# A change to a kernel

A Trainium2 kernel in raw Bass. Each change is traced through the code before it is run; then its result is given, and at the end why.

## The inputs

From the reference program:

~~~python
kernel_name = 'mk_seq_preln_d1_jaxref_r4_c6da50'
_drawn_inputs = setup_inputs
def setup_inputs(seed: int=0):
    np.random.seed(seed)
    _w = jnp.asarray
    def _L0_attn_setup():
        import jax, jax.numpy as jnp
        import numpy as np
        B, T, D = (4, 1024, 256)
        HD = 64
        H = D // HD
        C = 64
        key = jax.random.key(seed)
        k1, k2, k3 = jax.random.split(key, 3)
        out = jax.random.normal(k1, (B, T, D), jnp.float32)
        W_write = jax.random.normal(k2, (D, D), jnp.float32) * 0.03
        W_read = jax.random.normal(k3, (D, D), jnp.float32) * 0.03
        decay = jnp.full((H,), 4.6, jnp.float32)
        log_alpha = jnp.log(jnp.full((H,), 0.03, jnp.float32))
        return {'out': out, 'W_write': W_write, 'W_read': W_read, 'decay': decay, 'log_alpha': log_alpha}
    _L0_attn_in = _L0_attn_setup()
    def _L0_ffn_setup():
        import jax, jax.numpy as jnp
        import numpy as np
        NUM_EXPERTS = 8
        TOP_K = 2
        key = jax.random.key(seed)
        ks = jax.random.split(key, 6)
        B, S, D, F = (2, 512, 256, 1024)
        E = NUM_EXPERTS
        sd = 1.0 / np.sqrt(D)
        sf = 1.0 / np.sqrt(F)
        return {'x': jax.random.normal(ks[0], (B, S, D), dtype=jnp.float32), 'gate_w': jax.random.normal(ks[1], (E, D), dtype=jnp.float32) * sd, 'w1': jax.random.uniform(ks[2], (F, E, D), dtype=jnp.float32, minval=-sd, maxval=sd), 'b1': jax.random.uniform(ks[3], (E, F), dtype=jnp.float32, minval=-sd, maxval=sd), 'w2': jax.random.uniform(ks[4], (D, E, F), dtype=jnp.float32, minval=-sf, maxval=sf), 'b2': jax.random.uniform(ks[5], (E, D), dtype=jnp.float32, minval=-sf, maxval=sf)}
    _L0_ffn_in = _L0_ffn_setup()
    _d = {'L0_attn_out': _L0_attn_in['out'], 'L0_attn_W_write': _L0_attn_in['W_write'], 'L0_attn_W_read': _L0_attn_in['W_read'], 'L0_attn_decay': _L0_attn_in['decay'], 'L0_attn_log_alpha': _L0_attn_in['log_alpha'], 'L0_ffn_gate_w': _L0_ffn_in['gate_w'], 'L0_ffn_w1': _L0_ffn_in['w1'], 'L0_ffn_b1': _L0_ffn_in['b1'], 'L0_ffn_w2': _L0_ffn_in['w2'], 'L0_ffn_b2': _L0_ffn_in['b2']}
    _x0 = _d['L0_attn_out']
    _d['L0_attn_out'] = jax.random.normal(jax.random.fold_in(jax.random.key(seed), 1), (2, 2048, 256), dtype=_x0.dtype)
    del _x0
    return _d
def setup_inputs(seed=0):
    import zlib
    import numpy as np
    out = dict(_drawn_inputs(seed))
    spreads = {'L0_attn_decay': (4.599999904632568, 0.2), 'L0_attn_log_alpha': (-3.5065579414367676, 0.2)}
    factors = {'L0_ffn_b1': 8.0, 'L0_ffn_b2': 8.0}
    for name, (base, spread) in spreads.items():
        noise = np.random.default_rng([zlib.crc32(name.encode()), seed]).standard_normal(out[name].shape)
        drawn = base * np.exp(spread * noise) if base else spread * noise
        out[name] = jnp.asarray(drawn.astype(out[name].dtype))
    for name, factor in factors.items():
        out[name] = (out[name] * factor).astype(out[name].dtype)
    return out
~~~

## The kernel

This version passes the check below. Parts that the changes do not touch are left out, as marked.

~~~python
from contextlib import ExitStack
import numpy as np
import concourse.bass as bass
from concourse import mybir
F32 = mybir.dt.float32
F16 = mybir.dt.float16
BF16 = mybir.dt.bfloat16
I32 = mybir.dt.int32
U32 = mybir.dt.uint32
ALU = mybir.AluOpType
ACT = mybir.ActivationFunctionType
AX = mybir.AxisListType
P = 128
B, T, D = 2, 2048, 256
H, HD = 4, 64
E, F = 8, 1024
KD = D // P
MF = F // P
NCH = T // P
# ... lines 20 to 30 left out
WSCALE = 64.0
# ... lines 32 to 34 left out
HIGH_LOW = ((0, 0), (0, 1), (1, 0))
# ... lines 36 to 44 left out
UNIT = [sum(2 if w else 1 for w in WIDE[:i]) for i in range(NT + 1)]
# ... lines 46 to 80 left out
def build(nc, x, w_write, w_read, decay, log_alpha, gate_w, experts, b1, b2, const, out):
    with ExitStack() as ctx:
        def sb(name, shape, dt=F32):
            return ctx.enter_context(nc.sbuf_tensor(name, shape, dt))
        def sem(name):
            return ctx.enter_context(nc.semaphore(name))
        sent = nc.dram_tensor("sent_rows", (E * CAP, ROW), F32, kind="Internal").ap()
        x_rows = x.rearrange("b t d -> (b t) d")
        weights = sb("weights", [P, (NPIECE + 1) * PIECE])
        halves = weights[:].bitcast(F16)
        consts = sb("consts", [P, NCONST])
        def const_of(name, rows=P):
            a, w = CONST[name]
            return consts[0:rows, a:a + w]
        ident = const_of("ident")
# ... lines 96 to 104 stand in the diff
        alphas = sb("alphas", [P, H + KD])
        decayM = sb("decayM", [P, 2, KD, P])
# ... lines 107 to 113 stand in the diff
        zcol = sb("zcol", [P, B * KD, 1])
        base = sb("base", [P, E])
        token_i = sb("token_i", [P, 2 * NCH], I32)
        pad = sb("pad", [P, 2, ROW])
        tab = sb("tab", [P, 4 * E + 9 * NF])
        cmp, cmp2, cmp3 = (sb(n, [P, E * TOK // HALF]) for n in ("cmp", "cmp2", "cmp3"))
        tab_i = sb("tab_i", [P, 2 * NT], I32)
        tile_row_i = tab_i[:, 0:NT]
        tile_exp_i = tab_i[:, NT:2 * NT]
        tile_in = sb("tile_in", [P, 8, E + 1])
        b1_cur = sb("b1_cur", [P, 2, MF])
        gate_cur = sb("gate_cur", [P, 8])
        tileT = sb("tileT", [P, KD * TILE])
        ARENA = 13144
        arena = sb("arena", [P, ARENA])
        at = [0]
        def carve(words):
            a = at[0]
            at[0] += words
            assert at[0] <= ARENA, at[0]
            return arena[:, a:a + words]
        xt = carve(2 * 2 * D).rearrange("p (s b d) -> p s b d", s=2, b=2)
        xn = carve(2 * 2 * D).rearrange("p (s b d) -> p s b d", s=2, b=2)
        xnT = carve(2 * 2 * KD * (P + 1)).bitcast(F16).rearrange("p (h s b k t) -> p h s b k t", h=2, s=2, b=2, k=KD)
        keys = carve(2 * 2 * D).rearrange("p (s b d) -> p s b d", s=2, b=2)
        queries = carve(2 * 2 * D).rearrange("p (s b k t) -> p s b k t", s=2, b=2, k=KD)
        vals = carve(2 * D).rearrange("p (b d) -> p b d", b=2)
        scores = carve(2 * H * P).rearrange("p (b s k t) -> p b s k t", b=2, s=2, k=KD)
# ... lines 142 to 153 stand in the diff
        turned = carve(2 * 2 * KD * TILE // 2).bitcast(F16).rearrange("p (s h k t) -> p s h k t", s=2, h=2, k=KD)
        b2_cur = carve(2 * D).rearrange("p (s d) -> p s d", s=2)
        act = carve(2 * 2 * TILE).rearrange("p (s w) -> p s w", s=2)
        h_hi = carve(4 * TILE).bitcast(F16).rearrange("p (s w) -> p s w", s=4)
        h_lo = carve(4 * TILE).bitcast(F16).rearrange("p (s w) -> p s w", s=4)
        yout = carve(4 * D).rearrange("p (s d) -> p s d", s=4)
        assert at[0] <= end_early
        zrow = arena[:, end_one:end_one + 2 * D]
        assert end_one + 2 * D <= ARENA
        small_at = [0]
        tiny = sb("tiny", [P, 188])
# ... lines 165 to 186 left out
        pick = sb("pick", [P, B, 2, E])
        picked = sb("picked", [P, B, 2, E])
        mask = sb("mask", [P, B, E], BF16)
        psum = ctx.enter_context(nc.psum_tensor("psum", [P, 8, 512], F32))
# ... lines 191 to 198 left out
        ps_read = psum[:, 5, :].rearrange("p (b k t) -> p b k t", b=2, k=KD)
        ps_state = psum[:, 6, 0:B * KD * HD].rearrange("p (b k i) -> p b k i", b=2, k=KD)
        ps_proj = psum[:, 7, :].rearrange("p (b d) -> p b d", b=2)
        ps_h = psum[:, 3:5, :]
        ps_y = [psum[:, bank, :].rearrange("p (l d) -> p l d", l=2) for bank in (0, 2, 5, 6)]
# ... lines 204 to 209 stand in the diff
        setup_pool = sem("setup_pool")
        x_in = [sem(f"x_in{s}") for s in range(2)]
        w_in = [sem(f"w_in{s}") for s in range(4)]
        row_out = [sem(f"row_out{s}") for s in range(ROWS)]
        x1_out = [sem(f"x1_out{s}") for s in range(2)]
        zrow_out = sem("zrow_out")
# ... lines 216 to 222 stand in the diff
            "picked_done", "slot_i_done", "base_done", "gates_done", "token_done", "whi_done", "wlo_done")}
        early_done = sem("early_done")
        wide_done = sem("wide_done")
        half_done = sem("half_done")
        table_step = sem("table_step")
        pad_out = sem("pad_out")
        b2_in = [sem(f"b2_in{s}") for s in range(2)]
        tile_ld = [sem(f"tile_ld{s}") for s in range(4)]
        rows_ld = [sem(f"rows_ld{s}") for s in range(2)]
        S2 = {n: sem(n) for n in ("turned_done", "thi_done", "tlo_done", "prep_done", "h_ps", "act_done", "hhi_done", "split_done", "l2_done", "ylow_done", "ybias_done",
                                  "yout_done")}
        added = sem("added")
        block = ctx.enter_context(nc.Block())
        def active(n, lag):
            return 0 <= n - lag < NCH
        def reached(eng, name, n):
            if n >= 0:
                eng.wait_ge(S[name], n + 1)
# ... lines 241 to 253 left out
        def res_of(n):
            a = (n % 4) * (B * D)
            return res[:, a:a + B * D].rearrange("p (b d) -> p b d", b=B)
        def both(rows, n):
            return rows[0:B * T, :].rearrange("(b t) d -> t b d", b=B)[n * P:(n + 1) * P]
        def splits(n):
            if n < FIRST or n >= NCH:
                return []
            done = 3 * min(n - FIRST, TRIPLES) + 2 * max(n - FIRST - TRIPLES, 0)
            return list(range(done, done + (3 if n < FIRST + TRIPLES else 2)))
# ... lines 264 to 280 left out
        def _(sp):
            def load_x(n, par):
                reached(sp, "res_done", n - 2)
                reached(sp, "xn_done", n - 2)
                sp.dma_start(xt[:, par], both(x_rows, n)).then_inc(x_in[par], 16)
# ... lines 286 to 293 stand in the diff
                reached(sp, "wlo_done", j - 4)
                o = (j + 1) * PIECE
                sp.dma_start(weights[:, o:o + PIECE], experts[j]).then_inc(w_in[j % 4], 16)
            def step(n):
                par = n % 2
                if active(n + 1, 0) and n > 0:
                    load_x(n + 1, 1 - par)
                for j in splits(n + 1):
                    load_piece(j)
                if n in (4, 5):
                    sp.wait_ge(setup_dve, 18)
                    for e in range((n - 4) * E // 2, (n - 3) * E // 2):
                        sp.dma_start(sent[e * CAP:e * CAP + TILE, :].rearrange("(p c) w -> p (c w)", c=2),
                                     pad[:].rearrange("p c w -> p (c w)")).then_inc(pad_out, 16)
                    if n == 5:
                        sp.wait_ge(setup_pool, 3)
                        sp.dma_start(out[TOK:TOK + TILE, :].rearrange("(p c) d -> p (c d)", c=2),
                                     zrow).then_inc(zrow_out, 16)
                if n == NCH + 1:
                    sp.wait_ge(early_done, 1)
                    for m in range(NCH - LAG - ROWS, NCH - LAG):
                        scattered(sp, m)
                    for name in ("res_done", "xT_ps"):
                        reached(sp, name, NCH - 1)
                    reached(sp, "keys_done", NCH - 2)
                    load_rows(0)
                    load_rows(1)
                if active(n, 3):
# ... lines 322 to 325 left out
                    sp.dma_start(both(out, m), res_of(m)).then_inc(x1_out[1 - par], 16)
            def load_rows(i):
# ... lines 328 to 334 left out
                added_unit(sp, UNIT[i + 1] - 9)
                for c, u in enumerate(units(i)):
                    sp.dma_start(tile_in[:, u % 8], sent[bass.ds(r + c * P, P), D:ROW]).then_inc(tile_ld[i % 4], 16)
            def load_bias(i):
                came(sp, "ybias_done", UNIT[max(i - 1, 0)] - 1)
                e = sp.value_load(tile_exp_i[0:1, i:i + 1], min_val=0, max_val=E - 1)
                sp.dma_start(b2_cur[:, i % 2], b2[bass.ds(e, 1), :].to_broadcast([P, D])).then_inc(b2_in[i % 2], 16)
            stage_one(step, 0)
            step(NCH + 2)
            for name in ("val_ps", "score_ps"):
                reached(sp, name, NCH - 1)
            load_bias(0)
            for i in range(2, NT):
                if i == NE:
                    sp.wait_ge(wide_done, 1)
                    for m in range(NCH - ROWS, NCH):
                        scattered(sp, m)
                    sp.wait_ge(pad_out, 16 * E)
                if i == NE + 1:
                    sp.wait_ge(half_done, 1)
                load_rows(i)
                load_bias(i - 1)
            load_bias(NT - 1)
        @block.gpsimd
        def _(pool):
# ... lines 360 to 367 stand in the diff
            pool.wait_ge(setup_pool, 1)
            def step(n):
                par = n % 2
                if active(n, 5):
                    m = n - 5
                    if m == 0:
                        pool.wait_ge(setup_dve, 18)
# ... lines 375 to 377 left out
                for lag, moments, ve, rs, shift, got, mid, end, last, used, ago in (
# ... lines 379 to 382 left out
                    if active(n, lag):
# ... lines 384 to 386 left out
                        pool.tensor_scalar(ve, moments[:, :, 1], EPS, None, ALU.add)
                        pool.tensor_scalar(shift, moments[:, :, 0], -1.0, None, ALU.mult).then_inc(S[mid], 1)
# ... lines 389 to 391 left out
                        pool.tensor_tensor(shift, shift, rs, ALU.mult).then_inc(S[last], 1)
                if active(n, 0):
                    pool.tensor_scalar(gain1[par], rs1[par], 1.0, None, ALU.add).then_inc(S["gain1_done"], 1)
# ... lines 395 to 407 left out
            def add(i):
# ... lines 409 to 416 left out
                for u in units(i):
                    came(pool, "yout_done", u)
                    at_u = tile_in[:, u % 8, E:E + 1].bitcast(I32)
                    pool.indirect_dma_start(
                        out=out, out_offset=bass.IndirectOffsetOnAxis(ap=at_u, axis=0),
                        in_=yout[:, u % 4], in_offset=None, compute_op=ALU.add).then_inc(added, 16)
# ... lines 423 to 426 left out
        def _(a):
            for src, dst in ((decay, gam), (log_alpha, alphas)):
                a.dma_start(dst[:, 0:H], src.rearrange("(a h) -> a h", a=1).to_broadcast([P, H])).then_inc(decay_in, 16)
            a.wait_ge(decay_in, 32)
            a.activation(gam[:], gam[:], ACT.Exp, scale=-1.0).then_inc(setup_act, 1)
            a.wait_ge(setup_dve, 3)
# ... lines 433 to 436 left out
            a.wait_ge(setup_dve, 7)
# ... lines 438 to 440 left out
            a.activation(decayC[:], lng[:, H:H + KD], ACT.Exp, scale=float(P)).then_inc(setup_act, 1)
# ... lines 442 to 446 left out
            def split_high(j):
                a.wait_ge(w_in[j % 4], 16 * (j // 4 + 1))
                reached(a, "wlo_done", j - 1)
                a.activation(halves[:, j * 2 * PIECE:j * 2 * PIECE + PIECE], weights[:, (j + 1) * PIECE:(j + 2) * PIECE],
                             ACT.Copy, scale=WSCALE).then_inc(S["whi_done"], 1)
            def normed_transposed(m):
                reached(a, "mT_ps", m)
                reached(a, "logit_ps", m - 1)
                a.activation(xmT.rearrange("p b k t -> p (b k t)"), ps_mT.rearrange("p b k t -> p (b k t)"),
                             ACT.Copy).then_inc(S["mT_done"], 1)
            def high_tile(i):
# ... lines 458 to 460 left out
                a.activation(turned[:, i % 2, 0, :, 0:n].rearrange("p k (g t) -> p k g t", t=SQ),
                             tileT[:, 0:KD * n].rearrange("p (g k t) -> p k g t", k=KD, t=SQ),
                             ACT.Copy).then_inc(S2["thi_done"], 1)
# ... lines 464 to 466 left out
            def normalise(m):
                reached(a, "shift2_done", m)
                if m < 2:
                    a.wait_ge(setup_dve, 14)
                scattered(a, m - ROWS)
                for b in range(B):
# ... lines 473 to 481 stand in the diff
                reached(a, "state_ps", m - 2)
                for h in range(H):
                    d = slice(h * HD, (h + 1) * HD)
                    last = a.activation(keys[:, s, :, d], xn[:, s, :, d], ACT.Copy,
                                        scale=decayK[:, h:h + 1])
                last.then_inc(S["keys_done"], 1)
            def chunk_values(m):
                reached(a, "val_ps", m)
                reached(a, "state_ps", m - 1)
                reached(a, "read_ps", m - 1)
                a.activation(vals, ps_val, ACT.Copy, scale=1.0 / WSCALE).then_inc(S["val_done"], 1)
# ... lines 493 to 499 left out
                                        bias=shift1[s][:, b:b + 1])
                last.then_inc(S["xn_done"], 1)
            def reads_high(m):
# ... lines 503 to 512 stand in the diff
                s = m % 2
                reached(a, "xT_ps", m)
                reached(a, "score_ps", m - 2)
                reached(a, "val_ps", m - 2)
                a.activation(xnT[:, 0, s, :, :, 0:P].rearrange("p b k t -> p (b k) t"),
                             ps_xT_of(m).rearrange("p b k t -> p (b k) t"), ACT.Copy).then_inc(S["xT_done"], 1)
            def last_column(m):
                if m < NCH:
                    reached(a, "xT_ps", m)
                reached(a, "read_ps", m - 3)
                s = (m - 1) % 2
                for k in range(KD):
                    src = zcol[:, 0:B] if m == NCH else ps_xT_of(m)[:, :, k, 0:1]
                    a.activation(queries[:, s, :, k, P - 1:P], src, ACT.Copy, scale=decayQ[:, k, P - 1:P])
                src = zcol[:] if m == NCH else ps_xT_of(m)[:, :, :, 0:1].rearrange("p b k t -> p (b k) t")
                a.activation(xnT[:, 0, s, :, :, P:P + 1].rearrange("p b k t -> p (b k) t"), src,
                             ACT.Copy).then_inc(S["xcol_done"], 1)
            def chunk_residual(m):
                s = m % 2
                reached(a, "gain1_done", m)
                loaded(a, x1_out[s], m - 4, s)
                for b in range(B):
                    last = a.activation(res_of(m)[:, b], xt[:, s, b], ACT.Identity, scale=gain1[s][:, b:b + 1],
# ... lines 536 to 551 stand in the diff
                    chunk_keys(n - 1)
                if active(n, 2):
# ... lines 554 to 563 stand in the diff
                    reads_high(n - 2)
                if active(n, 3):
                    normalise(n - 3)
            chunk_high(0)
            chunk_high(1)
# ... lines 569 to 577 left out
            def gelu(g):
# ... lines 579 to 582 left out
                if g == 0:
                    reached(a, "read_ps", NCH - 1)
                    reached(a, "state_ps", NCH - 2)
# ... lines 586 to 617 left out
        def _(v):
            v.memset(ones16[:], 1.0).then_inc(setup_dve, 1)
            def split_low(j):
                reached(v, "whi_done", j)
                v.scalar_tensor_tensor(out=halves[:, j * 2 * PIECE + PIECE:(j + 1) * 2 * PIECE],
                                       in0=weights[:, (j + 1) * PIECE:(j + 2) * PIECE], scalar=WSCALE,
                                       in1=halves[:, j * 2 * PIECE:j * 2 * PIECE + PIECE], op0=ALU.mult,
                                       op1=ALU.subtract).then_inc(S["wlo_done"], 1)
            def moments(n):
                reached(v, "stats1_done", n)
                reached(v, "ve1_done", n - 1)
                for b in range(B):
                    last = v.bn_aggr(moments1[:, b], stats1[:, b])
                last.then_inc(S["moments1_done"], 1)
            def largest(m):
# ... lines 633 to 637 left out
                v.tensor_tensor(shifted, logit, top[:, :, 0:1].to_broadcast([P, B, E]),
                                ALU.subtract).then_inc(S["shifted_done"], 1)
# ... lines 640 to 642 left out
            def choose(m):
# ... lines 644 to 649 left out
                v.tensor_tensor(mask[:], pick[:, :, 0], pick[:, :, 1], ALU.add).then_inc(S["mask_done"], 1)
            def weigh_gates(m):
                reached(v, "exp_done", m)
                v.tensor_reduce(esum, shifted, AX.X, ALU.add).then_inc(S["esum_done"], 1)
                reached(v, "mask_done", m)
                v.tensor_tensor(masked, shifted, mask[:], ALU.mult).then_inc(S["masked_done"], 1)
            def place(m):
                reached(v, "rank_ps", m)
                reached(v, "base_done", m - 1)
                v.tensor_tensor(slots, ps_rank, base[:].unsqueeze(1).to_broadcast([P, B, E]),
                                ALU.add).then_inc(S["slots_done"], 1)
# ... lines 661 to 663 left out
                v.tensor_tensor(base[:], ps_total, base[:], ALU.add).then_inc(S["base_done"], 1)
                v.tensor_tensor(picked[:], pick[:], slots.unsqueeze(2).to_broadcast([P, B, 2, E]),
                                ALU.mult).then_inc(S["picked_done"], 1)
# ... lines 667 to 669 left out
                v.tensor_tensor(row[:, m % ROWS, :, D:D + E], masked, rsum.unsqueeze(2).to_broadcast([P, B, E]),
                                ALU.mult).then_inc(S["gates_done"], 1)
                reached(v, "picked_done", m)
                with nc.allow_low_precision(reason="whole numbers below 2**24"):
                    v.tensor_reduce(slot_i[:, m % ROWS], picked[:].rearrange("p b k e -> p (b k) e"), AX.X,
                                    ALU.add).then_inc(S["slot_i_done"], 1)
# ... lines 676 to 683 stand in the diff
                for b in range(B):
                    last = v.bn_stats(stats2[:, b], res_of(m)[:, b])
                last.then_inc(S["stats2_done"], 1)
            def residual_moments(m):
# ... lines 688 to 692 left out
            def logits(m):
                reached(v, "logit_ps", m)
                reached(v, "top_at_done", m - 1)
                v.tensor_copy(logit, ps_logit).then_inc(S["logit_done"], 1)
            def chunk_stats(m):
                s = m % 2
                reached(v, "moments1_done", m - 1)
                loaded(v, x_in[s], m, s)
# ... lines 701 to 706 stand in the diff
                reached(v, "xcol_done", m - 1)
                last = v.tensor_tensor(xnT[:, 1, s, :, :, 0:P].rearrange("p b k t -> p (b k) t"),
                                       ps_xT_of(m).rearrange("p b k t -> p (b k) t"),
                                       xnT[:, 0, s, :, :, 0:P].rearrange("p b k t -> p (b k) t"),
                                       ALU.subtract)
                if m > 0:
                    last = v.tensor_tensor(xnT[:, 1, 1 - s, :, :, P:P + 1].rearrange("p b k t -> p (b k) t"),
                                           ps_xT_of(m)[:, :, :, 0:1].rearrange("p b k t -> p (b k) t"),
                                           xnT[:, 0, 1 - s, :, :, P:P + 1].rearrange("p b k t -> p (b k) t"),
                                           ALU.subtract)
                last.then_inc(S["xlo_done"], 1)
            def weigh_scores(m):
                reached(v, "score_ps", m)
                reached(v, "read_ps", m - 1)
                for b in range(B):
                    last = v.tensor_tensor(scores[:, b].rearrange("p s k t -> p s (k t)"), ps_score[:, :, b],
                                           decayM[:].rearrange("p s k t -> p s (k t)"), ALU.mult)
                last.then_inc(S["score_done"], 1)
            def chunk_queries(m):
                s = m % 2
                if m == 0:
                    v.wait_ge(setup_act, 6)
                reached(v, "read_ps", m - 2)
                for b in range(B):
# ... lines 731 to 750 stand in the diff
                    chunk_low(n - 1)
                if n == NCH + 1:
# ... lines 753 to 788 stand in the diff
                ins.then_inc(table_step, 1)
                v.wait_ge(table_step, count[0])
            tiles, ends, firsts, spare = (tab[:, i * E:(i + 1) * E] for i in range(4))
            t_shift, t_exp, t_begin, t_off, t_end, t_first, t_own, t_base, t_start = (
                tab[:, 4 * E + i * NF:4 * E + (i + 1) * NF] for i in range(9))
            def count_tiles(rows, steps, n):
# ... lines 795 to 797 left out
                link(v.tensor_reduce(tiles, c3, AX.X, ALU.add))
                c4 = cmp[:, 0:E * E].rearrange("p (e j) -> p e j", e=E)
                link(v.tensor_tensor(c4, tiles.unsqueeze(1).to_broadcast([P, E, E]),
                                     const_of("upto").rearrange("p (e j) -> p e j", e=E), ALU.mult))
                link(v.tensor_reduce(ends, c4, AX.X, ALU.add))
            def early():
                reached(v, "base_done", NCH - LAG - 1)
                link(v.scalar_tensor_tensor(out=spare, in0=base[:], scalar=float(1 - TILE), in1=const_of("region"),
                                            op0=ALU.add, op1=ALU.subtract))
                count_tiles(spare, "step", TOK // TILE)
                t = slice(0, NE)
# ... lines 809 to 812 left out
                v.tensor_reduce(t_exp[:, t], c5, AX.X, ALU.add)
                v.tensor_tensor(spare, ends, tiles, ALU.subtract)
# ... lines 815 to 907 left out
            def low_tile(i):
# ... lines 909 to 911 left out
                v.tensor_tensor(view(1), tileT[:, 0:KD * n].rearrange("p (g k t) -> p k g t", k=KD, t=SQ), view(0),
                                ALU.subtract).then_inc(S2["tlo_done"], 1)
            def split(g):
# ... lines 915 to 918 left out
                v.tensor_tensor(h_lo[:, g % 4], act[:, g % 2], h_hi[:, g % 4],
                                ALU.subtract).then_inc(S2["split_done"], 1)
            def finish(i):
# ... lines 922 to 924 left out
                for u in units(i):
                    v.scalar_tensor_tensor(out=yout[:, u % 4], in0=ps_y[u % 4][:, 1], scalar=1.0 / WSCALE,
                                           in1=b2_cur[:, i % 2], op0=ALU.mult,
                                           op1=ALU.add).then_inc(S2["ylow_done"], 1)
                for u in units(i):
                    came(v, "ylow_done", u)
                    v.scalar_tensor_tensor(out=yout[:, u % 4], in0=ps_y[u % 4][:, 0], scalar=1.0 / WSCALE,
                                           in1=yout[:, u % 4], op0=ALU.mult,
                                           op1=ALU.add).then_inc(S2["ybias_done"], 1)
            def setup():
                v.wait_ge(setup_act, 1)
                v.tensor_scalar(gam[:], gam[:], 1.0, None, ALU.add).then_inc(setup_dve, 1)
                v.wait_ge(setup_dve, 2)
                v.reciprocal(gam[:], gam[:]).then_inc(setup_dve, 1)
                for got, table in ((1, alphas), (2, lng)):
                    v.wait_ge(setup_act, got)
                    for side in range(2):
                        rows = slice(side * HD, (side + 1) * HD)
                        v.tensor_copy(table[rows, H:H + KD],
                                      table[rows, 0:H].rearrange("p (k s) -> p k s", s=2)[:, :, side]).then_inc(setup_dve, 1)
                v.wait_ge(const_in, 16)
                v.tensor_copy(base[:], const_of("region")).then_inc(setup_dve, 1)
                v.tensor_copy(token_i[:], const_of("token")).then_inc(setup_dve, 1)
                v.tensor_copy(before16[:], before).then_inc(setup_dve, 1)
                v.wait_ge(setup_pool, 4)
                for c in range(2):
                    a0 = CONST["padtoken"][0] + c
                    v.tensor_copy(pad[:, c, ROW - 1:ROW].bitcast(I32), consts[:, a0:a0 + 1]).then_inc(setup_dve, 1)
                v.wait_ge(setup_dve, 12)
            def first_normalise(m):
                s = m % 2
                reached(v, "shift1_done", m)
                for b in range(B):
                    last = v.tensor_scalar(xn[:, s, b], xt[:, s, b], rs1[s][:, b:b + 1], shift1[s][:, b:b + 1],
                                           ALU.mult, ALU.add)
                last.then_inc(S["xn_done"], 1)
            def first_residual(m):
                s = m % 2
                reached(v, "gain1_done", m)
                for b in range(B):
                    last = v.tensor_scalar(res_of(m)[:, b], xt[:, s, b], gain1[s][:, b:b + 1], shift1[s][:, b:b + 1],
# ... lines 966 to 979 stand in the diff
                for side in range(2):
# ... lines 981 to 989 stand in the diff
            moments(1)
            setup()
            first_normalise(0)
# ... lines 993 to 999 left out
            chunk_stats(2)
            moments(2)
            chunk_queries(0)
# ... lines 1003 to 1009 stand in the diff
            residual_stats(NCH - 1)
            residual_moments(NCH - 1)
            largest(m)
            choose(m)
            weigh_gates(m)
            place(m)
            logits(m + 1)
# ... lines 1017 to 1019 left out
            weigh_gates(m + 1)
# ... lines 1021 to 1023 left out
            logits(m + 2)
# ... lines 1025 to 1028 left out
            weigh_gates(m + 2)
# ... lines 1030 to 1055 left out
        def _(pe):
            three = [(k, x, w) for k in range(KD) for x, w in HIGH_LOW]
# ... lines 1058 to 1060 left out
            def turn_normed(m):
                reached(pe, "xm_done", m)
                reached(pe, "logit_done", m - 1)
                for b in range(B):
                    for k in range(KD):
                        last = pe.transpose(ps_mT[:, b, k], row[:, m % ROWS, b, k * P:(k + 1) * P], ident)
# ... lines 1067 to 1079 stand in the diff
                if m == 0:
                    pe.wait_ge(gate_in, 32)
                for b in range(B):
                    for k in range(KD):
                        last = pe.matmul(ps_logit[:, b], xmT[:, b, k], gateT[:, k], start=(k == 0),
                                         stop=(k == KD - 1))
                last.then_inc(S["logit_ps"], 1)
            def rank(m):
                reached(pe, "mask_done", m)
                if m == 0:
                    pe.wait_ge(setup_dve, 18)
                reached(pe, "x1_done", min(m + 2, NCH - 1))
# ... lines 1092 to 1094 left out
                pe.matmul(ps_rank[:, 1], ones16[:], mask[:, 0], start=False, stop=True, skip_group_check=True)
                pe.matmul(ps_total, ones16[:], mask[:, 0], start=True, stop=False)
                pe.matmul(ps_total, ones16[:], mask[:, 1], start=False, stop=True).then_inc(S["rank_ps"], 1)
            def turn_chunk(m):
# ... lines 1099 to 1102 left out
                for b in range(B):
                    for k in range(KD):
                        last = pe.transpose(ps_xT_of(m)[:, b, k], xn[:, s, b, k * P:(k + 1) * P], ident)
                last.then_inc(S["xT_ps"], 1)
            def weigh(m):
# ... lines 1108 to 1110 left out
                for b in range(B):
                    for side in range(2):
                        d = slice(side * HD, (side + 1) * HD)
                        for k in range(KD):
                            for at, (x, y) in enumerate(HIGH_LOW):
                                last = pe.matmul(ps_score[:, side, b, k * P:(k + 1) * P],
                                                 xnT[d, x, s, b, k, 0:P], xnT[d, y, s, b, k, 1:P + 1],
                                                 start=(at == 0), stop=(at == 2))
                last.then_inc(S["score_ps"], 1)
            def values(m):
# ... lines 1121 to 1123 left out
                if m == 0:
                    pe.wait_ge(setup_dve, 14)
                for b in range(B):
                    for at, (k, x, w) in enumerate(three):
                        last = pe.matmul(ps_val[:, b], xnT[:, x, s, b, k, 1:P + 1], wwT16[:, w, k],
                                         start=(at == 0), stop=(at == len(three) - 1))
                last.then_inc(S["val_ps"], 1)
            def reads(m):
                s = m % 2
                reached(pe, "val_done", m)
                reached(pe, "state_done", m - 1)
                reached(pe, "queries_done", m)
# ... lines 1136 to 1142 stand in the diff
                            h = 2 * k + side
                            pe.matmul(ps_read[side * HD:(side + 1) * HD, b, k], vals[:, b, h * HD:(h + 1) * HD],
                                      scores[:, b, side, k], start=(b == 0 and k == 0), stop=True,
                                      skip_group_check=True)
                for b in range(B):
                    for k in range(KD):
                        for side in range(2):
                            d = slice(side * HD, (side + 1) * HD)
                            last = pe.matmul(ps_read[d, b, k], state[d, b, k], queries[d, s, b, k],
                                             start=False, stop=True, skip_group_check=True)
                last.then_inc(S["read_ps"], 1)
# ... lines 1154 to 1171 stand in the diff
                    turn_chunk(n - 1)
                if active(n, 3):
                    project(n - 3)
                if active(n, 4):
                    turn_normed(n - 4)
                if active(n, 2):
# ... lines 1178 to 1187 stand in the diff
                    states(n - 2)
            pe.wait_ge(setup_dve, 1)
            keep_warm(48)
            pe.wait_ge(const_in, 16)
# ... lines 1192 to 1201 left out
            def w2_of(e, m):
                both_halves = halves[:, bass.ds(e * EW + (2 * (2 + m // 4) * PIECE + m % 4 * D), 2 * PIECE)]
                return both_halves.rearrange("p (l c) -> p l c", l=2)[:, :, 0:D]
            e_of = {}
            def load_experts(i):
# ... lines 1207 to 1210 left out
                for n, e in enumerate(got):
                    e_of[i + n] = e
            def pair(f, z):
# ... lines 1214 to 1228 left out
                for r in range(4):
# ... lines 1230 to 1238 left out
                    if z is not None:
# ... lines 1240 to 1245 left out
                        to = ps_y[UNIT[t] % 4 if c == 0 else (UNIT[t] + 1) % 4]
                        at = slice(mm * cols + c * P, mm * cols + (c + 1) * P)
                        pe.matmul(to, h_hi[:, z % 4, at], w2_of(e_of[t], m), start=(m == 0), stop=(m == MF - 1),
                                  skip_group_check=True)
# ... lines 1250 to 1301 left out
~~~

## The check

Each version is built for the chip and then run in the instruction-level simulator with its race detector on. The run must end, and the outputs must be finite and agree with the reference within bounds. A version can fail by a data race, a semaphore race, a deadlock, NaN or inf, wrong values, a read of memory that it has not written, or a refusal by the build. The simulator fills memory that was never written with NaN and refuses most reads of bytes that still belong to an earlier tile. The race detector takes semaphore waits and drains, with what follows from them, as order. Queue order serves between TensorE's matmuls and transposes, except in the row-tile case below; on another engine it does not order a compute instruction's write after an earlier compute instruction's read, whatever the distance. It also counts as data races, when nothing orders them, two engines on one PSUM bank and 32-partition quadrant, reads included; two matmuls from different row tiles of one tiling mode into one bank and quadrant; and two Pool instructions in which different Q7 cores both read or both write the same 16 partitions, the cores being counted from each operand's start partition. A wait on an engine's compute instruction covers its earlier compute instructions. Most reads of SBUF or PSUM bytes last written under another tensor's name are refused, padding included.

## Change 1, to the kernel above

~~~diff
--- before.py
+++ after.py
@@ -96,9 +96,9 @@
         before = const_of("before")
         before16 = sb("before16", [P, P], BF16)
         ones16 = sb("ones16", [P, P], BF16)
-        proj16 = sb("proj16", [P, 2, 2, KD * D], F16)
-        wwT16 = proj16[:, :, 0].rearrange("p h (k d) -> p h k d", k=KD)
-        wrT16 = proj16[:, :, 1].rearrange("p h (k d) -> p h k d", k=KD)
+        ww16 = sb("ww16", [P, 2, KD * D], F16)
+        wwT16 = ww16[:].rearrange("p h (k d) -> p h k d", k=KD)
+        wrT = sb("wrT", [P, KD, D])
         gateT = sb("gateT", [P, KD, E])
         gam = sb("gam", [P, H])
         lng = sb("lng", [P, H + KD])
@@ -107,7 +107,6 @@
         decayQ = sb("decayQ", [P, KD, P])
         decayK = sb("decayK", [P, H])
         decayC = sb("decayC", [P, KD])
-        fade = sb("fade", [P, KD, P])
         b1T = sb("b1T", [P, E, MF])
         minus_half = sb("minus_half", [P, 1])
         warm = sb("warm", [P, 1])
@@ -142,12 +141,11 @@
         state = carve(B * KD * HD).rearrange("p (b k i) -> p b k i", b=2, k=KD)
         end_early = at[0]
         res = carve(4 * 2 * D)
-        readsT = carve(2 * 2 * KD * (P + 1)).bitcast(F16).rearrange("p (h s b k t) -> p h s b k t", h=2, s=2, b=2,
-                                                                    k=KD)
+        readsT = carve(2 * 2 * KD * (P + 1)).rearrange("p (s b k t) -> p s b k t", s=2, b=2, k=KD)
         xmT = carve(2 * D).rearrange("p (b k t) -> p b k t", b=2, k=KD)
         row_words = carve(ROWS * 2 * ROW)
         row = row_words.rearrange("p (s b w) -> p s b w", s=ROWS, b=2)
-        proj_words = row_words[:, 0:2 * KD * D].rearrange("p (w c) -> p w c", w=2)
+        ww_words = row_words[:, 0:KD * D]
         end_one = at[0]
         at[0] = 0
         tile_rows = carve(2 * 4 * TILE // 2).rearrange("p (s w) -> p s w", s=2)
@@ -204,6 +202,7 @@
         const_in = sem("const_in")
         decay_in = sem("decay_in")
         proj_in = sem("proj_in")
+        read_in = sem("read_in")
         gate_in = sem("gate_in")
         setup_act = sem("setup_act")
         setup_dve = sem("setup_dve")
@@ -216,7 +215,7 @@
         S = {n: sem(n) for n in (
             "stats1_done", "moments1_done", "ve1_done", "rs1_done", "shift1_done", "gain1_done", "xn_done", "xT_ps", "xT_done", "xcol_done", "xlo_done",
             "res_done", "keys_done", "queries_done", "val_ps", "val_done", "score_ps", "score_done",
-            "read_ps", "read_done", "readlo_done", "state_ps", "state_done", "proj_ps",
+            "read_ps", "read_done", "state_ps", "state_done", "proj_ps",
             "x1_done", "stats2_done", "moments2_done", "ve2_done", "rs2_done", "shift2_done", "xm_done",
             "mT_ps", "mT_done", "logit_ps", "logit_done", "top_done", "top_at_done", "shifted_done", "exp_done",
             "pick_done", "mask_done", "esum_done", "rsum_done", "masked_done", "rank_ps", "slots_done",
@@ -286,8 +285,8 @@
             load_x(0, 0)
             load_x(1, 1)
             sp.dma_start(consts[:], const).then_inc(const_in, 16)
-            for i, src in enumerate((w_write, w_read)):
-                sp.dma_start(proj_words[:, i], src.rearrange("p k d -> p (k d)")).then_inc(proj_in, 16)
+            sp.dma_start(ww_words, w_write.rearrange("p k d -> p (k d)")).then_inc(proj_in, 16)
+            sp.dma_start(wrT[:], w_read).then_inc(read_in, 16)
             sp.dma_start(gateT[:], gate_w).then_inc(gate_in, 16)
             sp.dma_start(b1T[:], b1).then_inc(gate_in, 16)
             def load_piece(j):
@@ -360,8 +359,7 @@
             pool.memset(minus_half[:], -0.5).then_inc(setup_pool, 1)
             pool.memset(zcol[:], 0.0)
             pool.memset(state[:], 0.0)
-            for part in range(2):
-                last = pool.memset(readsT[:, part, 0, :, :, 0:1], 0.0)
+            last = pool.memset(readsT[:, 0, :, :, 0:1], 0.0)
             last.then_inc(setup_pool, 1)
             pool.memset(zrow, 0.0).then_inc(setup_pool, 1)
             pool.memset(pad[:], 0.0).then_inc(setup_pool, 1)
@@ -473,9 +471,6 @@
                     last = a.activation(row[:, m % ROWS, b, 0:D], res_of(m)[:, b], ACT.Identity, scale=rs2[:, b:b + 1],
                                         bias=shift2[:, b:b + 1])
                 last.then_inc(S["xm_done"], 1)
-            def carry(m):
-                reached(a, "state_ps", m)
-                a.activation(state, ps_state, ACT.Copy).then_inc(S["state_done"], 1)
             def chunk_keys(m):
                 s = m % 2
                 reached(a, "xn_done", m)
@@ -503,10 +498,9 @@
                 s = m % 2
                 reached(a, "read_ps", m)
                 reached(a, "proj_ps", m - 1)
-                reached(a, "readlo_done", m - 1)
-                a.activation(readsT[:, 0, s, :, :, 1:P + 1].rearrange("p b k t -> p (b k) t"),
+                a.activation(readsT[:, s, :, :, 1:P + 1].rearrange("p b k t -> p (b k) t"),
                              ps_read.rearrange("p b k t -> p (b k) t"), ACT.Copy)
-                a.activation(readsT[:, 0, 1 - s, :, :, 0:1].rearrange("p b k t -> p (b k) t"),
+                a.activation(readsT[:, 1 - s, :, :, 0:1].rearrange("p b k t -> p (b k) t"),
                              ps_read[:, :, :, P - 1:P].rearrange("p b k t -> p (b k) t"),
                              ACT.Copy).then_inc(S["read_done"], 1)
             def chunk_high(m):
@@ -536,16 +530,14 @@
                                         bias=shift1[s][:, b:b + 1])
                 last.then_inc(S["res_done"], 1)
             def step(n):
-                if active(n, 3):
-                    carry(n - 3)
+                if active(n, 1):
+                    chunk_high(n - 1)
                 if 1 < n <= NCH + 1:
                     last_column(n - 1)
-                if active(n, 1):
-                    chunk_high(n - 1)
+                for j in splits(n)[0:1]:
+                    split_high(j)
                 if active(n, 1):
                     chunk_residual(n - 1)
-                for j in splits(n)[0:1]:
-                    split_high(j)
                 if active(n, 4):
                     normed_transposed(n - 4)
                 if 1 <= n < NCH:
@@ -554,10 +546,10 @@
                     chunk_values(n - 2)
                 if active(n, 5):
                     exponential(n - 5)
+                for j in splits(n)[1:]:
+                    split_high(j)
                 if active(n, 0):
                     chunk_normalise(n)
-                for j in splits(n)[1:]:
-                    split_high(j)
                 if n == NCH + 1:
                     high_tile(0)
                 if active(n, 2):
@@ -676,8 +668,7 @@
             def residual(m):
                 reached(v, "proj_ps", m)
                 reached(v, "res_done", m)
-                v.scalar_tensor_tensor(out=res_of(m), in0=ps_proj, scalar=1.0 / WSCALE, in1=res_of(m),
-                                       op0=ALU.mult, op1=ALU.add).then_inc(S["x1_done"], 1)
+                v.tensor_tensor(res_of(m), ps_proj, res_of(m), ALU.add).then_inc(S["x1_done"], 1)
             def residual_stats(m):
                 reached(v, "moments2_done", m - 1)
                 reached(v, "x1_done", m)
@@ -701,6 +692,14 @@
                 for b in range(B):
                     last = v.bn_stats(stats1[:, b], xt[:, s, b])
                 last.then_inc(S["stats1_done"], 1)
+            def carry(m):
+                reached(v, "state_ps", m)
+                reached(v, "read_ps", m)
+                reached(v, "state_done", m - 1)
+                for k in range(KD):
+                    last = v.scalar_tensor_tensor(out=state[:, :, k], in0=state[:, :, k], scalar=decayC[:, k:k + 1],
+                                                  in1=ps_state[:, :, k], op0=ALU.mult, op1=ALU.add)
+                last.then_inc(S["state_done"], 1)
             def chunk_low(m):
                 s = m % 2
                 reached(v, "xT_done", m)
@@ -731,20 +730,15 @@
                     last = v.tensor_tensor(queries[:, s, b, :, 0:P - 1], ps_xT_of(m)[:, b, :, 1:P],
                                            decayQ[:, :, 0:P - 1], ALU.mult)
                 last.then_inc(S["queries_done"], 1)
-            def reads_low(m):
-                s = m % 2
-                reached(v, "read_done", m)
-                for to, frm, slot in ((slice(1, P + 1), slice(0, P), s), (slice(0, 1), slice(P - 1, P), 1 - s)):
-                    last = v.tensor_tensor(readsT[:, 1, slot, :, :, to].rearrange("p b k t -> p (b k) t"),
-                                           ps_read[:, :, :, frm].rearrange("p b k t -> p (b k) t"),
-                                           readsT[:, 0, slot, :, :, to].rearrange("p b k t -> p (b k) t"),
-                                           ALU.subtract)
-                last.then_inc(S["readlo_done"], 1)
             def step(n):
                 if n == NCH:
                     early()
                 if active(n, 0):
                     chunk_stats(n)
+                if active(n, 3):
+                    carry(n - 3)
+                if active(n, 0):
+                    moments(n)
                 if active(n, 5):
                     largest(n - 5)
                 if active(n, 1):
@@ -753,36 +747,32 @@
                     reached(v, "xcol_done", NCH - 1)
                     v.tensor_copy(xnT[:, 1, (NCH - 1) % 2, :, :, P:P + 1].rearrange("p b k t -> p (b k) t"),
                                   zcol[:]).then_inc(S["xlo_done"], 1)
-                if active(n, 3):
-                    residual(n - 3)
-                if active(n, 0):
-                    moments(n)
                 if active(n, 5):
                     choose(n - 5)
                 if active(n, 3):
-                    residual_stats(n - 3)
+                    residual(n - 3)
+                for j in splits(n)[0:1]:
+                    split_low(j)
                 if active(n, 2):
                     weigh_scores(n - 2)
-                for j in splits(n)[0:1]:
-                    split_low(j)
+                if active(n, 3):
+                    residual_stats(n - 3)
+                if active(n, 1):
+                    chunk_queries(n - 1)
+                if active(n, 5):
+                    weigh_gates(n - 5)
                 if active(n, 3):
                     residual_moments(n - 3)
                 if n == NCH + 1:
                     turn(0)
-                if active(n, 5):
-                    weigh_gates(n - 5)
-                if active(n, 1):
-                    chunk_queries(n - 1)
-                if active(n, 4):
-                    logits(n - 4)
                 if active(n, 5):
                     place(n - 5)
                 for j in splits(n)[1:]:
                     split_low(j)
                 if n == NCH + 1:
                     low_tile(0)
-                if active(n, 2):
-                    reads_low(n - 2)
+                if active(n, 4):
+                    logits(n - 4)
             count = [0]
             def link(ins):
                 count[0] += 1
@@ -966,14 +956,11 @@
                                            ALU.mult, ALU.add)
                 last.then_inc(S["res_done"], 1)
             def projections_high():
-                v.wait_ge(proj_in, 32)
-                v.tensor_scalar(proj16[:, 0].rearrange("p w c -> p (w c)"), proj_words.rearrange("p w c -> p (w c)"),
-                                WSCALE, None, ALU.mult).then_inc(setup_dve, 1)
+                v.wait_ge(proj_in, 16)
+                v.tensor_scalar(ww16[:, 0], ww_words, WSCALE, None, ALU.mult).then_inc(setup_dve, 1)
             def projections_low():
                 v.wait_ge(setup_dve, 13)
-                v.scalar_tensor_tensor(out=proj16[:, 1].rearrange("p w c -> p (w c)"),
-                                       in0=proj_words.rearrange("p w c -> p (w c)"), scalar=WSCALE,
-                                       in1=proj16[:, 0].rearrange("p w c -> p (w c)"), op0=ALU.mult,
+                v.scalar_tensor_tensor(out=ww16[:, 1], in0=ww_words, scalar=WSCALE, in1=ww16[:, 0], op0=ALU.mult,
                                        op1=ALU.subtract).then_inc(setup_dve, 1)
             def mask_decay():
                 v.wait_ge(setup_act, 7)
@@ -981,9 +968,7 @@
                     for k in range(KD):
                         v.tensor_tensor(decayM[:, side, k, :], decayM[:, side, k, :], before,
                                         ALU.mult).then_inc(setup_dve, 1)
-                for k in range(KD):
-                    v.tensor_scalar(fade[:, k], ident, decayC[:, k:k + 1], None, ALU.mult).then_inc(setup_dve, 1)
-                v.wait_ge(setup_dve, 20)
+                v.wait_ge(setup_dve, 18)
             chunk_stats(0)
             moments(0)
             chunk_stats(1)
@@ -1003,7 +988,6 @@
             mask_decay()
             weigh_scores(0)
             chunk_queries(1)
-            reads_low(0)
             stage_one(step, 3)
             m = NCH - 3
             residual(NCH - 1)
@@ -1067,13 +1051,15 @@
                 last.then_inc(S["mT_ps"], 1)
             def project(m):
                 s = m % 2
-                reached(pe, "readlo_done", m)
+                reached(pe, "read_done", m)
+                if m == 0:
+                    pe.wait_ge(read_in, 16)
                 reached(pe, "x1_done", m - 1)
                 reached(pe, "base_done", m - 3)
                 for b in range(B):
-                    for at, (k, x, w) in enumerate(three):
-                        last = pe.matmul(ps_proj[:, b], readsT[:, x, s, b, k, 0:P], wrT16[:, w, k],
-                                         start=(at == 0), stop=(at == len(three) - 1))
+                    for k in range(KD):
+                        last = pe.matmul(ps_proj[:, b], readsT[:, s, b, k, 0:P], wrT[:, k], start=(k == 0),
+                                         stop=(k == KD - 1))
                 last.then_inc(S["proj_ps"], 1)
             def score_experts(m):
                 reached(pe, "mT_done", m)
@@ -1136,7 +1122,7 @@
                 if m == 0:
                     pe.wait_ge(setup_pool, 2)
                 reached(pe, "score_done", m)
-                reached(pe, "readlo_done", m - 1)
+                reached(pe, "read_done", m - 1)
                 for b in range(B):
                     for k in range(KD):
                         for side in range(2):
@@ -1154,18 +1140,11 @@
             def states(m):
                 s = m % 2
                 reached(pe, "keys_done", m)
-                if m == 1:
-                    pe.wait_ge(setup_dve, 20)
                 for b in range(B):
                     for h in range(H):
                         d, cols = slice(h % 2 * HD, (h % 2 + 1) * HD), slice(h * HD, (h + 1) * HD)
                         last = pe.matmul(ps_state[d, b, h // 2], keys[:, s, b, cols], vals[:, b, cols],
-                                         start=(b == 0 and h < 2), stop=True, skip_group_check=True)
-                if m > 0:
-                    for b in range(B):
-                        for k in range(KD):
-                            last = pe.matmul(ps_state[:, b, k], fade[:, k], state[:, b, k], start=False, stop=True,
-                                             skip_group_check=True)
+                                         start=True, stop=True)
                 last.then_inc(S["state_ps"], 1)
             def step(n):
                 if active(n, 1):
@@ -1178,10 +1157,10 @@
                     weigh(n - 2)
                 if active(n, 2):
                     values(n - 2)
+                if active(n, 4):
+                    score_experts(n - 4)
                 if active(n, 5):
                     rank(n - 5)
-                if active(n, 4):
-                    score_experts(n - 4)
                 if active(n, 2):
                     reads(n - 2)
                 if 2 <= n <= NCH:
~~~

### Trace

**Step 1. Hunks.**
- Setup: `proj16` becomes `ww16` (fp16, write weights) and `wrT` (fp32, read weights). `fade` goes, `readsT` becomes fp32, `ww_words` takes 512 words of `row`. Semaphore `read_in` replaces `readlo_done`.
- SP: `proj_in` now reaches 16, `read_in` 16.
- Pool: one memset of `readsT` column 0, slot 0.
- ACT: `carry` is removed, `reads_high` writes fp32, the step is reordered.
- DVE: `residual` drops 1/WSCALE; new `carry`; `reads_low` is removed; the step is reordered; weight splits are write-only; fade ops are gone, wait 20 becomes 18.
- PE: `project` in fp32, `reads` waits `read_done`, `states` loses the fade matmuls, `score_experts` moves before `rank`.

**Step 2. Space and shapes.** Removed: `proj16` 4096 B and `fade` 1024 B. Added: `ww16` 2048 B and `wrT` 2048 B. The total falls by 1024 B, and the semaphore count is unchanged. `readsT` still carves 1032 words: 2·2·2·129 fp32. Its memset view `[:, 0, :, :, 0:1]` is (b, k, 1), legal. The old source rearrange names `w_read` as p k d, matching `wrT` [P, 2, 256].

**Step 3. Weight scaling.** Formerly read weights were multiplied by 64 and the product divided by 64 in `residual`. Now neither is done, so the value agrees. `ww16` keeps factor 64, and `chunk_values` keeps `scale=1.0 / WSCALE`. `tensor_tensor` has one PSUM input, `ps_proj`, within the VectorE limit of one.

**Step 4. setup_dve by hand.** Memset 1, add 2, reciprocal 3, four table copies 7, base/token/before16 10, two pads 12, high 13, low 14, four decayM products 18. Waits on 13, 14 and 18 hold; the wait on 20 is gone from both sites.

**Step 5. First reads of new names.** `wrT`: `pe.wait_ge(read_in, 16)` at m=0 precedes its matmul. `ww_words`: `v.wait_ge(proj_in, 16)`. Both ACT `normalise` (m<2 waits 14) and Pool's first row use (waits 18) come after the weights in `row` are consumed. Column 0 of `readsT` slot 0: `reads(0)` on PE waits `setup_pool` 2, and `project(0)` follows on PE.

**Step 6. readsT reuse.** `reads_high(m)` writes slot s columns 1..128 and slot 1-s column 0. Last readers are `project(m-2)` and `project(m-1)`; `reached(a, "proj_ps", m - 1)` covers both. For m=1, column 0 of slot 0 is rewritten after `project(0)`. `project(m)` waits `read_done` m, incremented on the second activation, so both writes are covered. Only ACT now reads `ps_read`, and `reads(m)` waits `read_done` m-1. Nothing is left for the deleted `readlo_done` to protect.

**Step 7. The state recurrence.** Is the zero seed ordered before DVE? `setup()` has `v.wait_ge(setup_pool, 4)`, and the state memset precedes increment 2. `decayC` was already read by the fade ops after `v.wait_ge(setup_act, 7)`, in `mask_decay`, which still runs before step 3.
- m=0: `carry(0)` waits `state_ps` 1 and `read_ps` 1, so `reads(0)` has finished with `state`.
- m=7: it waits `state_done` 7, closing the DVE read-after-write hazard of which the Trainium skill warns. PE `reads(8)` waits `state_done` 8 before reading, and `states(8)` follows it, so bank 6 is not rewritten under DVE.
- Last: states run for 2 ≤ n ≤ 16, m = 0..14, so `state_ps` ends at 15. Would `carry(15)` hang? It needs DVE step 18. `stage_one` is not printed, but `residual(NCH - 1)` is called after it on DVE, and SP adds `step(NCH + 2)` by hand; both place its last step at 17, giving `carry(14)`.

The formula state·decay + ps_state equals the old identity-times-decay matmul, with the same per-partition, per-k factor.

**Step 8. start=True eight times in bank 6.** The skill's PSUM page says `first_mm` clears bits over bank × quadrant, not data. Each output here is one complete matmul and nothing accumulates later, so earlier columns keep their data. In `project`, b=0 closes before b=1 starts; its k=1 adds onto bits set by its k=0.

**Step 9. Second-stage overlay.** Does arena reuse hit `state`, now written by DVE? Early offsets: xt 0, xn 1024, xnT 2048, keys 3080, queries 4104, vals 5128, scores 5640, state 6664 to 6920. TILE is 256, as (p c) with c=2 shows. The later stage ends at 1024+1024+512+1024+1024+1024+1024 = 6656. It stays below `state`. Bank 6 as `ps_y` comes after `reads(15)`, which waited `state_done` 15.

**Step 10. PE swap and late logits.** Bank lines for `ps_logit`, `ps_rank`, `ps_mT` are left out. Would `score_experts(n-4)` overwrite `ps_proj` if its output lay in bank 7? Before the change, `project(2)` had no printed wait covering DVE `logits(0)`: `x1_done` 2 comes from an earlier DVE instruction and `base_done` is not awaited yet. That points away from bank 7, though `turn_chunk`'s waits are unseen. `turn_normed` waits `logit_done` m-1 and `score_experts` waits `mT_done`, the pair needed if logits share the mT bank; those waits are position-independent. `rank` keeps `x1_done` m+2, and `project` keeps `base_done` m-3.

**Step 11. xT bank.** ACT now does `chunk_high` before `last_column`. DVE `chunk_low` waits both `xT_done` m and `xcol_done` m-1 (the increment of `last_column(m)`), so no two engines read that bank together.

**Step 12. Cycles, step n=10.** ACT's second split waits `wlo_done` of the first, on DVE after `residual(7)`; `proj_ps` 7 needs `read_done` 7 from ACT step 9. DVE's second split comes after `place(5)`, hence after PE `rank(5)`. PE must pass `score_experts(6)` first, needing `mT_done` 6, which ACT issues before those splits. `weigh_gates(5)` needs `exp_done` 5, also earlier on ACT. `weigh_scores(8)` needs PE `weigh(8)`, fed by `chunk_low(9)`. At n=17, `turn(0)` feeds ACT `high_tile(0)`; DVE work ahead of it needs `exp_done` 12 and `proj_ps` 14, both available before ACT blocks. No cycle appears.

**Step 13. Weighing.** No fault follows from printed lines. The riskiest new access is DVE's in-place write of `state` beside PE reads, closed by `reached(v, "read_ps", m)` and PE's `state_done` m-1 wait. Residual doubt lies in the unseen bank map and in `turn_chunk`'s waits. The forecast is a pass.

Verdict before the run: it passes the check (chance of passing: 86 in 100).

### Result

The version passed the check.

## Why change 1 passed

A near version failed with a data race:

~~~text
PsumBankConflict: PSUM bank conflict (core 0): DVE READ(psum) and the earlier PE WRITE(psum) both use PSUM bank 0, partitions 0-31, and nothing orders them: the earlier instruction is PE instruction #134 and engine DVE is only synchronized with PE instructions through #130.
Prior Instruction I-9512 :  PE Matmult out=[dt.float32@psum_set+384:[[4096, 128], [1, 128]]] in=[dt.float32@consts_set:[[698, 128], [1, 128]], dt.float32@arena_set+1408:[[13144, 128], [1, 128]]] start_tensor_calc=True stop_tensor_calc=True is_transpose=True tile_size=(128, 128) tile_position=(0, 0)  update:S[xT_ps]++1
[cut]
~~~

From that version to this one:

~~~diff
--- before.py
+++ after.py
@@ -740,6 +740,4 @@
                 if active(n, 0):
                     moments(n)
-                if active(n, 1):
-                    chunk_queries(n - 1)
                 if active(n, 5):
                     largest(n - 5)
@@ -760,4 +758,6 @@
                 if active(n, 3):
                     residual_stats(n - 3)
+                if active(n, 1):
+                    chunk_queries(n - 1)
                 if active(n, 5):
                     weigh_gates(n - 5)
~~~

It holds because DVE `chunk_queries(m)` still runs after `chunk_low(m)`. The change moves `chunk_queries` up the step. It reads `ps_xT_of(m)`, but its printed waits are `setup_act` for m=0 and `reached(v, "read_ps", m - 2)`. Neither covers PE's transposes for chunk m. The cover comes from `reached(v, "xT_done", m)` in `chunk_low`: ACT increments `xT_done` only after `reached(a, "xT_ps", m)`. In this version `chunk_queries(n - 1)` stands after `residual_stats(n - 3)`, so `chunk_low(n - 1)` has already waited.

The near version put it directly after `moments(n)`, ahead of `chunk_low`. The message names a DVE read of bank 0 against a PE transpose with `update:S[xT_ps]++1`. Its input `arena+1408` is 1024 + 384, which is `xn` slot 0, b=1, k=1: the last transpose of an even chunk, likely m=2 at step 3. DVE was synchronized only through PE instruction #130, and the transpose is #134. The message does not name the DVE instruction; `chunk_queries` is likely, being the only call moved. The deciding rule, two engines on one bank and quadrant with no order, is in the message and in the Trainium skill's PSUM page.

The new in-place `carry` is held by its `state_ps`, `read_ps` and `state_done` waits.

On a chip. No chip run of this version is shown, and a pass in the simulator leaves that open.

The trace in hindsight. The forecast was right. Step 11 came nearest: it names `chunk_low`'s `xT_done` wait, but not that the moved `chunk_queries` lives off it. Steps 6 and 7 close the new `readsT` and `state` accesses soundly.

Step 10 is false: "had no printed wait covering DVE `logits(0)`". The old `project(2)` waited `readlo_done` for m=2, and `reads_low(2)` stood last in DVE step 4, after `logits(0)`. So its inference about bank 7 has no support; the bank of `ps_logit` stays open without the unprinted bank map. The pass settles that doubt for the simulator only, along with `turn_chunk`'s unseen waits. Step 13 ranks `state` as riskiest and omits the queries read.

To carry over. When a block that reads PSUM is moved within an engine's step, list its own waits; if none covers the producer, find the earlier block on that engine whose wait does, and check that it still comes first.
